# A change to a kernel

A Trainium2 kernel in raw Bass. Each change is traced through the code before it is run; then its result is given, and at the end why.

## The inputs

From the reference program:

~~~python
kernel_name = 'mk_seq_postln_d2_jaxref_r8_632a3b'
~~~

The reference program's inputs, by name, type and shape:

~~~text
L0_attn_x: float32 [1, 2048, 128]
L0_attn_qkv_w: float32 [128, 3072]
L0_attn_qkv_b: float32 [3072]
L0_attn_out_w: float32 [1024, 128]
L0_attn_out_b: float32 [128]
L0_ffn_wqkv: float32 [2, 128, 1536]
L0_ffn_q_scale: float32 [2, 64]
L0_ffn_k_scale: float32 [2, 64]
L0_ffn_wo: float32 [2, 512, 128]
L0_ffn_ln_g: float32 [2, 128]
L0_ffn_ln_b: float32 [2, 128]
L0_ffn_w1: float32 [2, 128, 682]
L0_ffn_b1: float32 [2, 682]
L0_ffn_w2: float32 [2, 341, 128]
L0_ffn_b2: float32 [2, 128]
L1_attn_mu_x: float32 [128]
L1_attn_W_x1: float32 [128, 160]
L1_attn_W_x2: float32 [128, 5, 32]
L1_attn_x_bias: float32 [5, 128]
L1_attn_W_r: float32 [128, 64]
L1_attn_W_w1: float32 [128, 64]
L1_attn_W_w2: float32 [64, 64]
L1_attn_b_w2: float32 [64]
L1_attn_W_k: float32 [128, 64]
L1_attn_W_v: float32 [128, 128]
L1_attn_W_g: float32 [128, 128]
L1_attn_u: float32 [16, 4]
L1_attn_gn_w: float32 [128]
L1_attn_gn_b: float32 [128]
L1_attn_W_o: float32 [128, 128]
L1_ffn_w_gate: int32 [384, 128]
L1_ffn_w_up: int32 [384, 128]
L1_ffn_w_down: int32 [128, 384]
~~~

## The kernel

This version passes the check below. Parts that the changes do not touch are left out, as marked.

~~~python
from contextlib import ExitStack
import numpy as np
import concourse.bass as bass
from concourse import mybir
ALU = mybir.AluOpType
ACT = mybir.ActivationFunctionType
AX = mybir.AxisListType.X
F32 = mybir.dt.float32
F16 = mybir.dt.float16
I32 = mybir.dt.int32
P = 128
D = 128
S = 2048
NT = S // P
CH = 512
NCH = S // CH
TPC = CH // P
LN_EPS = 1e-5
class Scope:
# ... lines 20 to 26 left out
    def sb(self, name, shape, dt=F32):
        return self.stack.enter_context(self.nc.sbuf_tensor(self.prefix + name, shape, dt, side=self.side))
    def ps(self, name, shape, dt=F32):
        return self.stack.enter_context(self.nc.psum_tensor(self.prefix + name, shape, dt))
    def sem(self, name):
        handle = self.nc.alloc_semaphore(name=self.prefix + name)
        Scope.used.append(handle)
        return handle
# ... lines 35 to 44 left out
def ge(eng, sem, value, alone=None):
    if isinstance(value, int):
        if value > 0:
            eng.wait_ge(sem, value)
# ... lines 49 to 52 left out
    eng.wait_ge(sem, value)
# ... lines 54 to 66 left out
def layernorm_block(nc, ln, name, rows, x_out):
    stats, mv, eps, std, rstd, shift = ln.stats, ln.mv, ln.eps, ln.std, ln.rstd, ln.shift
    ON_ACT, ON_POOL = 5, 3
    with Scope(nc, name) as sc:
        (eps_set, table_in, stats_done, var_done, std_done, rstd_done, shift_done, normed, normed_pool,
         normed_act) = (sc.sem(n) for n in ("eps_set", "table_in", "stats_done", "var_done", "std_done", "rstd_done",
                                            "shift_done", "normed", "normed_pool", "normed_act"))
        with nc.Block() as block:
            @block.vector
            def _(dve):
# ... lines 77 to 82 left out
                dve.wait_ge(std_done, 1)
                dve.reciprocal(rstd[:, :], std[:, :]).then_inc(rstd_done, 1)
                dve.wait_ge(rstd_done, 1)
                dve.scalar_tensor_tensor(shift[:, :], mv[:, :, 0], -1.0, rstd[:, :], ALU.mult,
                                         ALU.mult).then_inc(shift_done, 1)
                for t in range(ON_ACT + ON_POOL, NT):
                    dve.tensor_scalar(x_out[:, t, :], rows[:, t, :], mv[:, t, 0:1], rstd[:, t:t + 1],
                                      ALU.subtract, ALU.mult).then_inc(normed, 1)
            @block.gpsimd
            def _(pool):
                pool.wait_ge(rstd_done, 1)
                for t in range(ON_ACT, ON_ACT + ON_POOL):
                    pool.tensor_scalar(x_out[:, t, :], rows[:, t, :], mv[:, t, 0:1], rstd[:, t:t + 1],
                                       ALU.subtract, ALU.mult).then_inc(normed_pool, 1)
            @block.scalar
            def _(act):
                act.wait_ge(eps_set, 1)
                act.activation(std[:, 0:1], eps[:, :], ACT.Sqrt).then_inc(table_in, 1)
                act.wait_ge(table_in, 1)
                act.wait_ge(var_done, NT)
                act.activation(std[:, :], mv[:, :, 1], ACT.Sqrt, bias=eps[:, 0:1]).then_inc(std_done, 1)
                act.wait_ge(shift_done, 1)
                for t in range(ON_ACT):
                    act.activation(x_out[:, t, :], rows[:, t, :], ACT.Identity, scale=rstd[:, t:t + 1],
                                   bias=shift[:, t:t + 1]).then_inc(normed_act, 1)
def store_block(nc, x_sb, out_dram):
    with Scope(nc, "st_") as sc:
        stored = sc.sem("stored")
        with nc.Block() as block:
            @block.sync
            def _(sp):
                sp.dma_start(out_dram.rearrange("(t p) d -> p t d", p=P), x_sb[:, :, :]).then_inc(stored, 16)
                sp.wait_ge(stored, 16)
HEADS, HD = 16, 64
KT = NT
QC = NCH
SETS = 3
VW = HD + 1
LAST = HEADS - 1
PAIRS_A = KT // 2
TURNS = HEADS * QC
STEPS_A = TURNS * PAIRS_A
LAG = 3
RP, RW = 3, 4
LEAD_G = 6
LEAD_M = 12
W_COLS = 5 * HD
W_TURNED, W_QK, W_V = slice(2 * HD, 4 * HD), slice(0, 2 * HD), slice(4 * HD, 5 * HD)
EXP_SHIFT = 12 * float(np.log(2.0)) * HD ** 0.5
def phase_mha(nc, x_sb, ident, a, ln, local_scope, late_scope):
    with Scope(nc, "a_") as sc:
        attn = sc.sb("attn", [P, NT, HEADS * HD])
        mha_heads(nc, x_sb, ident, a, attn)
        late = LateWeights(late_scope, a)
        local = LocalWeights(local_scope, a)
        mha_out(nc, x_sb, ident, a, ln, attn, local, late)
    return local, late
def chunk(c):
    return slice(c * CH, (c + 1) * CH)
def mha_heads(nc, x_sb, ident, a, attn):
    with Scope(nc, "ah_") as sc:
        xh = sc.sb("xT_hi", [P, S], F16)
        xl = sc.sb("xT_lo", [P, S], F16)
        cos = sc.sb("cos", [P, S])
        sin = sc.sb("sin", [P, S])
        w32 = sc.sb("w_head", [P, W_COLS])
        wh = sc.sb("w_hi", [P, 2, W_COLS], F16)
        wl = sc.sb("w_lo", [P, 2, W_COLS], F16)
        bqk = sc.sb("bias_qk", [P, 2, HEADS])
        qa = sc.sb("q_hi_twice", [P, SETS, S], F16)
        ka = sc.sb("k_hi_lo", [P, SETS, S], F16)
        qb = sc.sb("max_q_lo", [P, SETS, S], F16)
        kb = sc.sb("one_k_hi", [P, SETS, S], F16)
# ... lines 156 to 163 stand in the diff
        pb = sc.sb("probs", [P, RP, 2, CH])
        ph = sc.sb("probs_hi", [P, RW, 2, CH], F16)
        pl = sc.sb("probs_lo", [P, RW, 2, CH], F16)
        rcp = sc.sb("rcp", [P, TPC])
        p_s = sc.ps("p_s", [P, 2, 2, CH])
        p_m = sc.ps("p_m", [P, 2, CH])
        p_o = sc.ps("p_o", [P, CH])
        p_a = sc.ps("p_a", [P, CH])
        (ident_in, w_in, bias_in, x_turned, xh_ready, xl_ready, v_ones, zeroed, consts, w_hi_done,
         w_split, turned_ready, proj_ready, rot_done, cos_done, r_done, hi_done, lo_done, spread, v_ready, vh_done,
         vl_done, m_ready, maxed, m_done, m_turned, mrow_ready, s_ready, exp_done, lo_pool, o_ready, rcp_done,
         o_free) = (sc.sem(n) for n in (
             "ident_in", "w_in", "bias_in", "x_turned", "xh_ready", "xl_ready", "v_ones", "zeroed", "consts",
             "w_hi_done", "w_split", "turned_ready", "proj_ready", "rot_done", "cos_done", "r_done",
             "hi_done", "lo_done", "spread", "v_ready", "vh_done", "vl_done", "m_ready", "maxed", "m_done", "m_turned",
             "mrow_ready", "s_ready", "exp_done", "lo_pool", "o_ready", "rcp_done", "o_free"))
        x_in = [sc.sem(f"x_in{c}") for c in range(NCH)]
        table_in = [sc.sem(f"table_in{c}") for c in range(NCH)]
        SPREAD = 6 * 16
        LAST_G = TURNS - 1
        def turned_bank(g):
            return p_s[:, g % 2, 0, :] if g < LEAD_G else p_a[:, :]
        def proj_bank(g):
            return p_s[:, g % 2, 1, :] if g < LEAD_G else p_a[:, :]
        def v_bank(g):
            return p_o if g < LEAD_G else p_a
        def v_tiles(g):
            return v_bank(g)[:, 0:TPC * HD].rearrange("p (t d) -> p t d", d=HD)
        with nc.Block() as block:
            @block.sync
            def _(sp):
                sp.dma_start(ident[:, :], a["ident"]).then_inc(ident_in, 16)
                for c in range(NCH):
                    sp.dma_start(x_sb[:, c * TPC:(c + 1) * TPC, :],
                                 a["x"][c * CH:(c + 1) * CH, :].rearrange("(t p) d -> p t d", p=P)).then_inc(x_in[c], 16)
                    if c == 0:
                        sp.dma_start(w32[:, :], a["w_heads"][0]).then_inc(w_in, 16)
                        sp.dma_start(bqk[:, :, :], a["b_qk"]).then_inc(bias_in, 16)
                    sp.dma_start(sin[:, chunk(c)], a["sin"][:, chunk(c)]).then_inc(table_in[c], 16)
                    sp.dma_start(cos[:, chunk(c)], a["cos"][:, chunk(c)]).then_inc(table_in[c], 16)
                sp.wait_ge(w_split, 1)
                sp.dma_start(w32[:, :], a["w_heads"][1]).then_inc(w_in, 16)
                for g in range(TURNS):
                    h, c = divmod(g, QC)
                    to, cs = h % SETS, chunk(c)
                    if c == 0 and 1 <= h < LAST:
# ... lines 210 to 222 stand in the diff
                    pool.wait_ge(w_in, 16 * (h + 1))
                    if h >= 2:
                        pool.wait_ge(v_ready, QC * (h - 1))
                    pool.tensor_copy(wh[:, h % 2, :], w32[:, :]).then_inc(w_hi_done, 1)
                    pool.wait_ge(w_hi_done, h + 1)
                    pool.tensor_tensor(wl[:, h % 2, :], w32[:, :], wh[:, h % 2, :], ALU.subtract).then_inc(w_split, 1)
                split_weights(0)
                pool.memset(vh[:, :, :, HD:VW], 1.0).then_inc(v_ones, 1)
                split_weights(1)
                for s in range(SETS):
                    pool.memset(kb[0:HD, s, :], 0.0).then_inc(zeroed, 1)
                    pool.memset(qb[0:HD, s, :], 0.0).then_inc(zeroed, 1)
                pool.wait_ge(zeroed, 2 * SETS)
                pool.memset(kb[0:1, :, :], 1.0).then_inc(zeroed, 1)
                for p in range(STEPS_A):
                    e, j = divmod(p, PAIRS_A)
                    pool.wait_ge(exp_done, p + 1)
                    pool.tensor_tensor(pl[:, p % RW, :, :], pb[:, p % RP, :, :], ph[:, p % RW, :, :],
                                       ALU.subtract).then_inc(lo_pool, 1)
                    if j == 3 and (e + 7) % QC == 0 and 2 <= (e + 7) // QC < HEADS:
                        split_weights((e + 7) // QC)
            @block.tensor
            def _(pe):
                pe.wait_ge(ident_in, 16)
                for c in range(NCH):
                    pe.wait_ge(x_in[c], 16)
                    if c >= 2:
                        pe.wait_ge(xl_ready, c - 1)
                    for t in range(TPC):
                        mm = pe.transpose(p_m[:, c % 2, t * P:(t + 1) * P], x_sb[:, c * TPC + t, :], ident[:, :])
                    mm.then_inc(x_turned, 1)
                pe.wait_ge(consts, 1)
                def project(out, g, which, ready):
                    h, c = divmod(g, QC)
                    w, cs = h % 2, chunk(c)
                    if c == 0:
                        pe.wait_ge(w_split, h + 1)
                    if h == 0:
                        pe.wait_ge(xl_ready, c + 1)
                    pe.matmul(out, wh[:, w, which], xh[:, cs], start=True, stop=False)
                    pe.matmul(out, wl[:, w, which], xh[:, cs], start=False, stop=False)
                    pe.matmul(out, wh[:, w, which], xl[:, cs], start=False, stop=True).then_inc(ready, 1)
                def project_v(g):
                    h, c = divmod(g, QC)
                    w = h % 2
                    for t in range(TPC):
                        o = v_bank(g)[:, t * HD:(t + 1) * HD]
                        ts = slice((c * TPC + t) * P, (c * TPC + t + 1) * P)
                        pe.matmul(o, xh[:, ts], wh[:, w, W_V], start=True, stop=False)
                        pe.matmul(o, xh[:, ts], wl[:, w, W_V], start=False, stop=False)
                        mm = pe.matmul(o, xl[:, ts], wh[:, w, W_V], start=False, stop=True)
                    mm.then_inc(v_ready, 1)
                def early(g):
                    if g >= 2:
                        pe.wait_ge(rot_done, g - 1)
                    project(turned_bank(g), g, W_TURNED, turned_ready)
                    if g >= 2:
                        pe.wait_ge(lo_done, g - 1)
                    project(proj_bank(g), g, W_QK, proj_ready)
                def early_v(g):
                    if g >= 1:
                        pe.wait_ge(vl_done, g)
                    project_v(g)
                def maxima(q, halves=(0, 1)):
                    e, i = divmod(q, PAIRS_A)
                    n, c = divmod(e, QC)
                    t, half = divmod(i, 2)
                    s, rows = n % SETS, slice((c * TPC + t) * P, (c * TPC + t + 1) * P)
                    if c == 0 and i == 0 and 0 in halves:
                        pe.wait_ge(spread, SPREAD * QC * (n + 1))
                    for b in halves:
                        if q >= 1:
                            pe.wait_ge(maxed, 2 * q - 1 + b)
                        pe.matmul(p_m[:, b, :], qa[:, s, rows], ka[:, s, chunk(2 * half + b)], start=True,
                                  stop=True).then_inc(m_ready, 1)
                def turn_max(e):
                    pe.wait_ge(m_done, e + 1)
                    for t in range(TPC):
                        mm = pe.matmul(p_a[0:1, t * P:(t + 1) * P], negm[:, t:t + 1], identh[:, :], start=True,
                                       stop=True)
                    mm.then_inc(m_turned, 1)
                def scores(p):
                    e, j = divmod(p, PAIRS_A)
                    n, c = divmod(e, QC)
                    s = n % SETS
                    if p >= 2:
                        pe.wait_ge(exp_done, p - 1)
                    for i in range(2):
                        ks = slice((2 * j + i) * P, (2 * j + i + 1) * P)
                        pe.matmul(p_s[:, p % 2, i, :], ka[:, s, ks], qa[:, s, chunk(c)], start=True, stop=False)
                        mm = pe.matmul(p_s[:, p % 2, i, :], kb[:, s, ks], qb[:, s, chunk(c)], start=False, stop=True)
                    mm.then_inc(s_ready, 1)
                def weigh(p, k):
                    e, j = divmod(p, PAIRS_A)
                    s, kt = e // QC % SETS, 2 * j + k
                    if k == 0:
                        if j == 0 and e >= 1:
                            pe.wait_ge(o_free, e)
                        pe.wait_ge(lo_pool, p + 1)
                    for i in range(TPC):
                        o = p_o[:, i * VW:(i + 1) * VW]
                        hi_i = ph[:, p % RW, k, i * P:(i + 1) * P]
                        lo_i = pl[:, p % RW, k, i * P:(i + 1) * P]
                        pe.matmul(o, hi_i, vh[:, s, kt, :], start=(kt == 0 and i == 0), stop=False,
                                  skip_group_check=True)
                        pe.matmul(o[:, 0:HD], hi_i, vl[:, s, kt, :], start=False, stop=False,
                                  skip_group_check=True)
                        mm = pe.matmul(o, lo_i, vh[:, s, kt, :], start=False, stop=(kt == KT - 1),
                                       skip_group_check=True)
                    if kt == KT - 1:
                        mm.then_inc(o_ready, 1)
                for g in range(LEAD_G - 1):
                    early(g)
                    if g >= 1:
                        early_v(g - 1)
                early_v(LEAD_G - 2)
                for q in range(PAIRS_A):
                    maxima(q)
                turn_max(0)
                early(LEAD_G - 1)
                early_v(LEAD_G - 1)
                for q in range(PAIRS_A, LEAD_M):
                    maxima(q)
                pe.wait_ge(lo_done, LEAD_G)
                pe.wait_ge(vl_done, LEAD_G)
                pe.wait_ge(zeroed, 2 * SETS + 1)
                pe.wait_ge(v_ones, 1)
                for p in range(STEPS_A):
                    e, j = divmod(p, PAIRS_A)
                    g = e + LEAD_G
                    if j == 0:
                        pe.wait_ge(mrow_ready, e + 1)
                    scores(p)
                    if p + LEAD_M < STEPS_A:
                        maxima(p + LEAD_M, (0,))
                    if p >= LAG:
                        weigh(p - LAG, 0)
                    if p + LEAD_M < STEPS_A:
                        maxima(p + LEAD_M, (1,))
                    if j == 0 and g <= LAST_G:
                        pe.wait_ge(vl_done, g)
                        project(turned_bank(g), g, W_TURNED, turned_ready)
                    if j == 1 and g <= LAST_G:
                        pe.wait_ge(rot_done, g + 1)
                        project(proj_bank(g), g, W_QK, proj_ready)
                    if j == 5 and e + 1 < TURNS:
                        if g <= LAST_G:
                            pe.wait_ge(lo_done, g + 1)
                        turn_max(e + 1)
                    if j == 6 and g <= LAST_G:
                        pe.wait_ge(mrow_ready, e + 2)
                        project_v(g)
                    if p >= LAG:
                        weigh(p - LAG, 1)
                for p in range(STEPS_A - LAG, STEPS_A):
                    for k in range(2):
                        weigh(p, k)
            @block.scalar
# ... lines 381 to 389 stand in the diff
                    act.activation(vh[:, h % SETS, c * TPC:(c + 1) * TPC, 0:HD], v_tiles(g),
                                   ACT.Copy).then_inc(vh_done, 1)
                def max_row(e):
                    n, c = divmod(e, QC)
                    act.wait_ge(m_turned, e + 1)
                    act.activation(qb[0:1, n % SETS, chunk(c)], p_a[0:1, :], ACT.Copy,
                                   bias=EXP_SHIFT).then_inc(mrow_ready, 1)
                for c in range(NCH):
                    act.wait_ge(x_turned, c + 1)
                    act.activation(xh[:, chunk(c)], p_m[:, c % 2, :], ACT.Copy).then_inc(xh_ready, 1)
                act.wait_ge(v_ones, 1)
                for g in range(LEAD_G - 1):
                    high(g)
                    if g >= 1:
                        high_v(g - 1)
                high_v(LEAD_G - 2)
                act.wait_ge(zeroed, 2 * SETS + 1)
                max_row(0)
                high(LEAD_G - 1)
                high_v(LEAD_G - 1)
                for p in range(STEPS_A):
                    e, j = divmod(p, PAIRS_A)
                    act.wait_ge(s_ready, p + 1)
                    act.activation(ph[:, p % RW, :, :], p_s[:, p % 2, :, :], ACT.Exp, scale=HD ** -0.5)
                    if p >= RP:
                        act.wait_ge(lo_pool, p - RP + 1)
                    act.activation(pb[:, p % RP, :, :], p_s[:, p % 2, :, :], ACT.Exp,
                                   scale=HD ** -0.5).then_inc(exp_done, 1)
                    if j == 5 and e + 1 < TURNS:
                        max_row(e + 1)
            @block.vector
            def _(dve):
                def rotate_sin(g):
                    h, c = divmod(g, QC)
                    dve.wait_ge(turned_ready, g + 1)
                    if g < QC:
                        dve.wait_ge(table_in[c], 32)
                    if g >= 1:
                        dve.wait_ge(r_done, g)
                    dve.scalar_tensor_tensor(rot[:, :], turned_bank(g), bqk[:, 1, h:h + 1], sin[:, chunk(c)], ALU.add,
                                             ALU.mult).then_inc(rot_done, 1)
                def rotate_cos(g):
                    h, c = divmod(g, QC)
                    dve.wait_ge(proj_ready, g + 1)
                    dve.scalar_tensor_tensor(proj_bank(g), proj_bank(g), bqk[:, 0, h:h + 1], cos[:, chunk(c)], ALU.add,
                                             ALU.mult).then_inc(cos_done, 1)
                def rotate_sum(g):
                    dve.wait_ge(cos_done, g + 1)
                    dve.wait_ge(rot_done, g + 1)
# ... lines 439 to 451 stand in the diff
                    dve.tensor_copy(vh[:, h % SETS, c * TPC:(c + 1) * TPC, 0:HD], v_tiles(g)).then_inc(vh_done, 1)
                def low_v(g):
                    h, c = divmod(g, QC)
                    dve.wait_ge(vh_done, g + 1)
                    dve.tensor_tensor(vl[:, h % SETS, c * TPC:(c + 1) * TPC, :], v_tiles(g),
                                      vh[:, h % SETS, c * TPC:(c + 1) * TPC, 0:HD], ALU.subtract).then_inc(vl_done, 1)
                def reduce_max(q, halves=(0, 1)):
                    e, i = divmod(q, PAIRS_A)
                    t, half = divmod(i, 2)
                    if i == 0 and e >= 1 and 0 in halves:
                        dve.wait_ge(m_done, e)
                    for b in halves:
                        dve.wait_ge(m_ready, 2 * q + b + 1)
                        dve.tensor_reduce(part[:, t, 2 * half + b:2 * half + b + 1], p_m[:, b, :], AX,
                                          ALU.max).then_inc(maxed, 1)
                def negate_max(e):
                    dve.wait_ge(maxed, 2 * PAIRS_A * (e + 1))
                    if e >= 1:
                        dve.wait_ge(m_turned, e)
                    dve.tensor_reduce(negm[:, :], part[:, :, :], AX, ALU.max, negate=True).then_inc(m_done, 1)
                def normalise(e):
                    n, c = divmod(e, QC)
                    dve.wait_ge(o_ready, e + 1)
                    o = p_o[:, 0:TPC * VW].rearrange("p (t w) -> p t w", w=VW)
                    dve.reciprocal(rcp[:, :], o[:, :, HD]).then_inc(rcp_done, 1)
                    dve.wait_ge(rcp_done, e + 1)
                    dve.tensor_tensor(attn[:, c * TPC:(c + 1) * TPC, n * HD:(n + 1) * HD], o[:, :, 0:HD],
                                      rcp[:, :].unsqueeze(2).to_broadcast([P, TPC, HD]), ALU.mult).then_inc(o_free, 1)
                dve.wait_ge(ident_in, 16)
                dve.tensor_copy(identh[:, :], ident[:, :]).then_inc(consts, 1)
                for c in range(NCH):
                    dve.wait_ge(xh_ready, c + 1)
                    dve.tensor_tensor(xl[:, chunk(c)], p_m[:, c % 2, :], xh[:, chunk(c)],
                                      ALU.subtract).then_inc(xl_ready, 1)
                dve.wait_ge(bias_in, 16)
                for g in range(LEAD_G - 1):
                    rotate_sin(g)
                    rotate_cos(g)
                    rotate_sum(g)
                    if g >= 1:
                        low(g - 1)
                        low_v(g - 1)
                low(LEAD_G - 2)
                low_v(LEAD_G - 2)
                for q in range(PAIRS_A):
                    reduce_max(q)
                negate_max(0)
                rotate_sin(LEAD_G - 1)
                rotate_cos(LEAD_G - 1)
                rotate_sum(LEAD_G - 1)
                low(LEAD_G - 1)
                low_v(LEAD_G - 1)
                for q in range(PAIRS_A, LEAD_M):
                    reduce_max(q)
# ... lines 506 to 515 stand in the diff
                        if j == 1:
                            rotate_cos(g)
                        if j == 2:
                            rotate_sum(g)
                        if j == 4:
                            low(g)
                    if p + LEAD_M < STEPS_A:
                        reduce_max(p + LEAD_M, (1,))
                    if j == 3 and e + 1 < TURNS:
                        negate_max(e + 1)
                    if g <= LAST_G:
                        if j == 3:
                            high(g)
                        if j == 7:
                            high_v(g)
                            low_v(g)
                normalise(TURNS - 1)
def mha_out(nc, x_sb, ident, a, ln, attn, local, late):
    IC = HEADS * HD // P
    with Scope(nc, "ao_") as sc:
        wo = sc.sb("wo", [P, IC, D])
        bo = sc.sb("bo", [P, 1, D])
        bv = sc.sb("bias_v", [P, IC])
        bvw = sc.sb("bias_v_wide", [P, IC, P])
        bias = sc.sb("bias", [P, 1, D])
        xb = sc.sb("x_plus_bias", [P, NT, D])
        aT = sc.sb("attnT", [P, 2, IC, P])
        rows = sc.sb("rows", [P, NT, D])
        p_t = sc.ps("p_t", [P, 2, 2, CH])
        p_y = sc.ps("p_y", [P, 2, CH])
        p_b = sc.ps("p_b", [P, CH])
        widened, bias_turned, bias_done = (sc.sem(n) for n in ("widened", "bias_turned", "bias_done"))
        w_in, biased, turned, copied_a, copied_b, y_ready, rows_ready = (
            sc.sem(n) for n in ("w_in", "biased", "turned", "copied_a", "copied_b", "y_ready", "rows_ready"))
        with nc.Block() as block:
            @block.sync
            def _(sp):
                sp.dma_start(bo[:, :, :], a["b_o"]).then_inc(w_in, 16)
                sp.dma_start(bv[:, :], a["b_v"]).then_inc(w_in, 16)
                sp.dma_start(wo[:, :, :], a["wo_a"].rearrange("(c p) d -> p c d", p=P)).then_inc(w_in, 16)
                local.start(sp)
                late.start(sp)
            @block.tensor
            def _(pe):
                def turn(t):
                    if t >= 2:
                        pe.wait_ge(copied_a, t - 1)
                        pe.wait_ge(copied_b, t - 1)
                    for c in range(IC):
                        mm = pe.transpose(p_t[:, t % 2, c // 4, (c % 4) * P:(c % 4 + 1) * P],
                                          attn[:, t, c * P:(c + 1) * P], ident[:, :])
                    mm.then_inc(turned, 1)
                turn(0)
                pe.wait_ge(widened, 1)
                for c in range(IC):
                    mm = pe.matmul(p_b[:, 0:D], bvw[:, c, :], wo[:, c, :], start=(c == 0), stop=(c == IC - 1))
                mm.then_inc(bias_turned, 1)
                for t in range(NT):
                    if t + 1 < NT:
                        turn(t + 1)
                    pe.wait_ge(copied_a, t + 1)
                    pe.wait_ge(copied_b, t + 1)
                    if t >= 2:
                        pe.wait_ge(rows_ready, t - 1)
                    for c in range(IC):
                        mm = pe.matmul(p_y[:, t % 2, 0:D], aT[:, t % 2, c, :], wo[:, c, :], start=(c == 0),
                                       stop=(c == IC - 1))
                    mm.then_inc(y_ready, 1)
            @block.scalar
            def _(act):
                for t in range(NT):
                    act.wait_ge(turned, t + 1)
                    if t >= 2:
                        act.wait_ge(y_ready, t - 1)
                    act.activation(aT[:, t % 2, 0:4, :], p_t[:, t % 2, 0, :].rearrange("p (c t) -> p c t", t=P),
                                   ACT.Copy).then_inc(copied_a, 1)
# ... lines 592 to 656 left out
HEADS_B, DH, WINDOW = 8, 64, 64
INNER = HEADS_B * DH
# ... lines 659 to 677 left out
class LocalWeights:
    QUARTER = NT // 4
    def __init__(self, sc, a):
# ... lines 681 to 690 left out
        self.wqh = sc.sb("wqkv_hi", [P, 3 * INNER], F16)
        self.wql = sc.sb("wqkv_lo", [P, 3 * INNER], F16)
# ... lines 693 to 734 left out
    def prepare(self, dve, l, ident, made):
# ... lines 736 to 744 left out
        dve.tensor_tensor(self.wql[:, :], self.wqkv[:, l, :], self.wqh[:, :], ALU.subtract).then_inc(made, 1)
        self.scale_table(dve, l, 0, made)
def phase_local(nc, x_sb, ident, ln, lw):
    with Scope(nc, "b_") as sc:
        x0 = sc.sb("x_in", [P, NT, D])
        h_tok = sc.sb("h_tok", [P, NT + 1, D])
        with Scope(nc, "bi_") as si:
            kept = si.sem("kept")
# ... lines 753 to 772 left out
def shift_block(nc, name, x_sb, h_tok, meanwhile=None):
    H = D // 2
    with Scope(nc, name) as sc:
        shifted = sc.sem("shifted")
        first_zeroed, made = sc.sem("first_zeroed"), sc.sem("made")
# ... lines 778 to 789 left out
def local_attention(nc, l, x_sb, h_tok, ident, lw):
    with Scope(nc, f"ba{l}_") as sc:
# ... lines 792 to 794 left out
        hTh = sc.sb("hT_hi", [P, 2, KEYS], F16)
        hTl = sc.sb("hT_lo", [P, 2, KEYS], F16)
# ... lines 797 to 806 left out
        vah = sc.sb("v_a_hi", [P, 4, INNER], F16)
        val = sc.sb("v_a_lo", [P, 4, INNER], F16)
        vbh = sc.sb("v_b_hi", [WINDOW, 4, INNER], F16)
        vbl = sc.sb("v_b_lo", [WINDOW, 4, INNER], F16)
# ... lines 811 to 814 left out
        ptah = sc.sb("probsT_a_hi", [P, HEADS_B, P], F16)
        ptal = sc.sb("probsT_a_lo", [P, HEADS_B, P], F16)
        ptbh = sc.sb("probsT_b_hi", [WINDOW, HEADS_B, P], F16)
        ptbl = sc.sb("probsT_b_lo", [WINDOW, HEADS_B, P], F16)
# ... lines 819 to 827 left out
        (hTh_ready, vah_done, vbh_done, pth_done, tab_ready, mask_ready, hs_ready, hT_turned, hT_carry, hT_ready,
         qk_ready, squared, t_done, ssq_done, t3_done, clamped, rinv_done, roped, q_turned, k_turned, qT_ready,
         kT_ready, kT_carry, va_ready, va_done, vb_ready, vb_done, s_ready, max_done, exp_done, pt_turned, pt_done,
         o_ready, rcp_done, at_ready, at_turned, atT_ready, y_ready, x_updated) = (sc.sem(n) for n in (
# ... lines 832 to 836 left out
        with nc.Block() as block:
# ... lines 838 to 882 left out
            def _(pe):
                pe.wait_ge(lw.qkv_in[l], 32)
                pe.wait_ge(mask_ready, 2)
                def split_matmul(out, buf, tokens, which):
                    cs = slice(which * INNER, (which + 1) * INNER)
                    pe.matmul(out, hTh[:, buf, tokens], wqh[:, cs], start=True, stop=False)
                    pe.matmul(out, hTh[:, buf, tokens], wql[:, cs], start=False, stop=False)
                    return pe.matmul(out, hTl[:, buf, tokens], wqh[:, cs], start=False, stop=True)
# ... lines 891 to 914 left out
                def step(j, u):
# ... lines 916 to 971 left out
                    if live(j, 4):
# ... lines 973 to 976 left out
                        for h in range(HEADS_B):
                            cs = slice(h * DH, (h + 1) * DH)
                            parts = ((ptah, vah), (ptah, val), (ptal, vah), (ptbh, vbh), (ptbh, vbl), (ptbl, vbh))
                            for i, (p, v) in enumerate(parts):
                                mm = pe.matmul(p_o[:, cs], p[:, h, :], v[:, b, cs], start=(i == 0), stop=(i == 5))
# ... lines 982 to 984 left out
            def _(act):
                def high_probs(t, g, tail):
# ... lines 987 to 989 left out
                    act.activation(dst[:, GRP * g:GRP * g + GRP, :],
                                   p_p[0:rows, :].rearrange("p (h t) -> p h t", h=GRP), ACT.Copy,
# ... lines 992 to 1000 left out
                def step(j, u):
                    if live(j, 0):
# ... lines 1003 to 1005 left out
                        act.activation(hTh[:, u % 2, WINDOW:KEYS], p_v[:, 0:P], ACT.Copy).then_inc(hTh_ready, 1)
                    if live(j, 4):
                        high_probs(j - 4, 0, 0)
                    if live(j, 2):
# ... lines 1010 to 1012 left out
                        act.activation(qT[:, v % 2, :, :], p_q[:, :].rearrange("p (c t) -> p c t", c=PAIRS),
                                       ACT.Copy).then_inc(qT_ready, 1)
                        ge(act, k_turned, t + 1)
                        ge(act, kT_carry, t)
                        act.activation(kT[:, v % 2, :, WINDOW:KEYS], p_k[:, :].rearrange("p (c t) -> p c t", c=PAIRS),
                                       ACT.Copy).then_inc(kT_ready, 1)
                    if live(j, 5):
# ... lines 1020 to 1022 left out
                        act.activation(atT[:, :, :], p_x[:, :].rearrange("p (c t) -> p c t", c=PAIRS),
                                       ACT.Copy, scale=1.0 / PROB_SCALE).then_inc(atT_ready, 1)
# ... lines 1025 to 1028 left out
                    if live(j, 1):
                        ge(act, va_ready, j)
                        ge(act, o_ready, j - 4)
                        act.activation(vah[:, (u - 1) % 4, :], p_v[:, :], ACT.Copy).then_inc(vah_done, 1)
# ... lines 1033 to 1039 left out
                    if live(j, 1):
                        ge(act, vb_ready, j)
                        act.activation(vbh[:, (u - 1) % 4, :], p_v[0:WINDOW, :], ACT.Copy).then_inc(vbh_done, 1)
# ... lines 1043 to 1048 left out
            def _(dve):
                dve.nop().then_inc(mask_ready, 2)
                def low_probs(t, g, tail):
                    ge(dve, pth_done, 4 * t + 2 * g + tail + 1)
                    rows = WINDOW if tail else P
                    hi, dst = (ptbh, ptbl) if tail else (ptah, ptal)
                    hs_ = slice(GRP * g, GRP * g + GRP)
                    dve.scalar_tensor_tensor(dst[:, hs_, :], p_p[0:rows, :].rearrange("p (h t) -> p h t", h=GRP),
                                             PROB_SCALE, hi[:, hs_, :], ALU.mult, ALU.subtract).then_inc(pt_done, 1)
                def low_v(t, u, hi, lo, hi_done, lo_done, rows):
                    ge(dve, hi_done, t + 1)
                    dve.tensor_tensor(lo[:, u % 4, :], p_v[0:rows, :], hi[:, u % 4, :],
                                      ALU.subtract).then_inc(lo_done, 1)
# ... lines 1062 to 1082 left out
                def step(j, u):
# ... lines 1084 to 1095 left out
                    if live(j, 0):
                        ge(dve, hTh_ready, j + 1)
                        dve.tensor_tensor(hTl[:, u % 2, WINDOW:KEYS], p_v[:, 0:P], hTh[:, u % 2, WINDOW:KEYS],
                                          ALU.subtract).then_inc(hT_ready, 1)
# ... lines 1100 to 1133 left out
def geglu(nc, l, x_sb, h_tok, ident, lw):
# ... lines 1135 to 1138 left out
    with Scope(nc, f"bg{l}_") as sc:
# ... lines 1140 to 1148 left out
        ones_set, turned, hT_ready, ag_ready, gelu_done, hidden, y_ready, x_updated = (
            sc.sem(n) for n in ("ones_set", "turned", "hT_ready", "ag_ready", "gelu_done", "hidden",
# ... lines 1151 to 1234 left out
def rwkv_mix(nc, x_sb, ident, a, late, xi, tw, g_sb, g_th):
    GATE = a["ww1"].shape[1]
    with Scope(nc, "cm_") as sc:
# ... lines 1238 to 1250 left out
        (x_transposed, pad_set, xT_ready, delta_ready, z_ready, low_ready, tanh_low, mu_ready, tmp_ready,
         mixed, tw_ready, tw_done, g_ready, g_done) = (sc.sem(n) for n in (
             "x_transposed", "pad_set", "xT_ready", "delta_ready", "z_ready", "low_ready", "tanh_low",
             "mu_ready", "tmp_ready", "mixed", "tw_ready", "tw_done", "g_ready", "g_done"))
        with nc.Block() as block:
            @block.tensor
            def _(pe):
# ... lines 1258 to 1264 left out
                for c in range(NCH):
# ... lines 1266 to 1281 left out
                    cs = slice(c * CH, (c + 1) * CH)
# ... lines 1283 to 1286 left out
                    pe.matmul(p_tw[0:GATE, :], ww1[:, :], xi[:, 1, cs], start=True, stop=True).then_inc(tw_ready, 1)
# ... lines 1288 to 1294 left out
            def _(act):
                for c in range(NCH):
                    act.wait_ge(x_transposed, c + 1)
                    act.activation(xTp[:, 1 + c * CH:1 + (c + 1) * CH], p_x[:, c % 2, :],
                                   ACT.Copy).then_inc(xT_ready, 1)
                for c in range(NCH):
# ... lines 1301 to 1306 left out
                    cs = slice(c * CH, (c + 1) * CH)
                    act.wait_ge(tw_ready, c + 1)
                    act.activation(tw[:, cs], p_tw[0:GATE, :], ACT.Tanh).then_inc(tw_done, 1)
                    act.wait_ge(g_ready, c + 1)
                    act.activation(g_th[:, cs], p_g[:, :], ACT.Tanh, scale=0.5).then_inc(g_done, 1)
                    act.activation(g_sb[:, cs], p_g[:, :], ACT.Copy).then_inc(g_done, 1)
            @block.vector
            def _(dve):
# ... lines 1315 to 1317 left out
                def delta_z(c):
                    dve.wait_ge(xT_ready, c + 1)
                    dve.tensor_tensor(delta[:, c * CH:(c + 1) * CH], xTp[:, c * CH:(c + 1) * CH],
                                      xTp[:, 1 + c * CH:1 + (c + 1) * CH], ALU.subtract).then_inc(delta_ready, 1)
# ... lines 1322 to 1347 left out
def rwkv_scan(nc, a, late, xi, tw, o_sb):
# ... lines 1349 to 1354 left out
    with Scope(nc, "cs_") as sc:
# ... lines 1356 to 1367 left out
        (w_ready, k_ready, v_ready, r_ready, exp_done, dec_done, v_done, kv_done, scanned, m_done, pr_done,
         zeroed, carried, o_ready, o_done) = (sc.sem(n) for n in (
             "w_ready", "k_ready", "v_ready", "r_ready", "exp_done", "dec_done", "v_done", "kv_done",
             "scanned", "m_done", "pr_done", "zeroed", "carried", "o_ready", "o_done"))
        with nc.Block() as block:
            @block.tensor
            def _(pe):
# ... lines 1375 to 1384 left out
                for n in range(STEPS):
                    c, h = divmod(n, HCH)
                    cs, rs = slice(c * CH, (c + 1) * CH), slice(h * P, (h + 1) * P)
                    if n >= 1:
                        pe.wait_ge(exp_done, n)
                    pe.matmul(p_w[:, :], ww2[:, rs], tw[:, cs], start=True, stop=True).then_inc(w_ready, 1)
                    if n >= 1:
                        pe.wait_ge(v_done, n)
                    pe.matmul(p_v[:, :], w[:, 2, rs], xi[:, V_, cs], start=True, stop=True).then_inc(v_ready, 1)
                    if n >= 1:
                        pe.wait_ge(kv_done, n)
                    pe.matmul(p_k[:, :], w[:, 1, rs], xi[:, K_, cs], start=True, stop=True).then_inc(k_ready, 1)
                    if n >= 1:
                        pe.wait_ge(pr_done, n)
                    pe.matmul(p_r[:, :], w[:, 0, rs], xi[:, R_, cs], start=True, stop=True).then_inc(r_ready, 1)
# ... lines 1400 to 1403 left out
            def _(act):
                act.wait_ge(late.scan_in, late.SCAN)
                for n in range(STEPS):
# ... lines 1407 to 1413 left out
                    act.wait_ge(v_ready, n + 1)
                    if n >= 2:
                        act.wait_ge(kv_done, n - 1)
                    act.activation(v_sb[:, n % 2, :], p_v[:, :], ACT.Copy).then_inc(v_done, 1)
                    if h == HCH - 1:
                        c = n // HCH
                        if c >= 1:
                            act.wait_ge(o_ready, HCH * c)
                            act.activation(o_sb[:, (c - 1) * CH:c * CH], p_o[:, (c - 1) % 2, :],
                                           ACT.Copy).then_inc(o_done, 1)
                act.wait_ge(o_ready, STEPS)
                act.activation(o_sb[:, (NCH - 1) * CH:], p_o[:, (NCH - 1) % 2, :], ACT.Copy).then_inc(o_done, 1)
            @block.vector
            def _(dve):
# ... lines 1428 to 1430 left out
                for n in range(STEPS):
# ... lines 1432 to 1443 left out
                    dve.scalar_tensor_tensor(m[:, n % 2, :], kv[:, n % 2, :], cols[:, 1, h:h + 1],
                                             st[:, h, c % 2, 0:CH], ALU.mult, ALU.add).then_inc(m_done, 1)
                    dve.wait_ge(m_done, n + 1)
# ... lines 1447 to 1450 left out
def rwkv_out(nc, x_sb, ident, ln, late, o_sb, g_sb, g_th):
    NG = NT * HEADS_C
    wo, gn = late.wo, late.gn
    with Scope(nc, "co_") as sc:
# ... lines 1455 to 1467 left out
        (step, squared, ssq_done, std_done, gated, transposed, oT_ready, y_ready, rows_ready) = (
            sc.sem(n) for n in ("dve_step", "squared", "ssq_done", "std_done", "gated", "transposed",
# ... lines 1470 to 1472 left out
        with nc.Block() as block:
            @block.vector
            def _(dve):
# ... lines 1476 to 1480 left out
                dve.tensor_tensor(heads(oc), heads(o_sb), mean[:, :].unsqueeze(2).to_broadcast([P, NG, V_C]),
                                  ALU.subtract).then_inc(step, 1)
# ... lines 1483 to 1499 left out
                for c in range(NCH):
                    cs = slice(c * CH, (c + 1) * CH)
                    dve.scalar_tensor_tensor(oc[:, cs], sq[:, cs], 0.5, gate[:, cs], ALU.mult,
# ... lines 1503 to 1509 left out
            def _(act):
# ... lines 1511 to 1514 left out
                for c in range(NCH):
                    act.wait_ge(transposed, c + 1)
                    act.activation(oT[:, c * CH:(c + 1) * CH], p_t[:, c % 2, :], ACT.Copy).then_inc(oT_ready, 1)
# ... lines 1518 to 1537 left out
def phase_int_ffn(nc, x_sb, ident, a, ln, late):
# ... lines 1539 to 1542 left out
    with Scope(nc, "d_") as sc:
# ... lines 1544 to 1556 left out
        w_ready, x_transposed, xT_ready, gate_up, tanh_done, act_done, hidden, y_ready, rows_ready = (
            sc.sem(n) for n in names)
        with nc.Block() as block:
# ... lines 1560 to 1591 left out
            def _(act):
                for c in range(NCH):
                    act.wait_ge(x_transposed, c + 1)
                    act.activation(xT[:, c * CH:(c + 1) * CH], p_x[:, c % 2, :], ACT.Copy).then_inc(xT_ready, 1)
# ... lines 1596 to 1659 left out
def _rotation_tables():
    f = np.float32
    half = HD // 2
# ... lines 1663 to 1666 left out
def _layouts(i):
# ... lines 1668 to 1670 left out
    w = i["L0_attn_qkv_w"].reshape(D, 3, HEADS, HD)
    order = np.concatenate([np.arange(0, HD, 2), np.arange(1, HD, 2)])
    turned = np.roll(order, HD // 2)
    a["w_heads"] = c(np.concatenate([w[:, 0][..., order], w[:, 1][..., order], w[:, 0][..., turned],
                                     w[:, 1][..., turned], w[:, 2]], -1).transpose(1, 0, 2))
    b = i["L0_attn_qkv_b"].reshape(3, HEADS, HD)
    a["b_qk"] = c(np.stack([np.concatenate([b[0][:, o], b[1][:, o]], -1).T for o in (order, turned)], 1))
    a["b_v"] = c(b[2].reshape(HEADS * HD // P, P).T)
# ... lines 1679 to 1725 left out
~~~

## The check

Each version is built for the chip and then run in the instruction-level simulator with its race detector on. The run must end, and the outputs must be finite and agree with the reference within bounds. A version can fail by a data race, a semaphore race, a deadlock, NaN or inf, wrong values, a read of memory that it has not written, or a refusal by the build. The simulator fills memory that was never written with NaN and refuses most reads of bytes that still belong to an earlier tile.

## Change 1, to the kernel above

~~~diff
--- before.py
+++ after.py
@@ -156,8 +156,8 @@
         vh = sc.sb("v_hi", [P, SETS, KT, VW], F16)
         vl = sc.sb("v_lo", [P, SETS, KT, HD], F16)
         rot = sc.sb("rot_sin", [P, CH])
-        hi = sc.sb("hi", [P, CH], F16)
-        lo = sc.sb("lo", [P, CH], F16)
+        hi = sc.sb("hi", [P, 2, CH], F16)
+        lo = sc.sb("lo", [P, 2, CH], F16)
         part = sc.sb("part_max", [P, TPC, 4])
         negm = sc.sb("neg_max", [P, TPC], F16)
         identh = sc.sb("ident_f16", [P, P], F16)
@@ -210,13 +210,13 @@
                         sp.wait_ge(w_split, h + 1)
                         sp.dma_start(w32[:, :], a["w_heads"][h + 1]).then_inc(w_in, 16)
                     sp.wait_ge(hi_done, g + 1)
-                    sp.dma_start(ka[0:HD, to, cs], hi[HD:P, :]).then_inc(spread, 16)
-                    sp.dma_start(kb[HD:P, to, cs], hi[HD:P, :]).then_inc(spread, 16)
-                    sp.dma_start(qa[0:HD, to, cs], hi[0:HD, :]).then_inc(spread, 16)
-                    sp.dma_start(qa[HD:P, to, cs], hi[0:HD, :]).then_inc(spread, 16)
+                    sp.dma_start(ka[0:HD, to, cs], hi[HD:P, g % 2, :]).then_inc(spread, 16)
+                    sp.dma_start(kb[HD:P, to, cs], hi[HD:P, g % 2, :]).then_inc(spread, 16)
+                    sp.dma_start(qa[0:HD, to, cs], hi[0:HD, g % 2, :]).then_inc(spread, 16)
+                    sp.dma_start(qa[HD:P, to, cs], hi[0:HD, g % 2, :]).then_inc(spread, 16)
                     sp.wait_ge(lo_done, g + 1)
-                    sp.dma_start(ka[HD:P, to, cs], lo[HD:P, :]).then_inc(spread, 16)
-                    sp.dma_start(qb[HD:P, to, cs], lo[0:HD, :]).then_inc(spread, 16)
+                    sp.dma_start(ka[HD:P, to, cs], lo[HD:P, g % 2, :]).then_inc(spread, 16)
+                    sp.dma_start(qb[HD:P, to, cs], lo[0:HD, g % 2, :]).then_inc(spread, 16)
             @block.gpsimd
             def _(pool):
                 def split_weights(h):
@@ -381,9 +381,9 @@
             def _(act):
                 def high(g):
                     act.wait_ge(r_done, g + 1)
-                    if g >= 1:
-                        act.wait_ge(spread, SPREAD * g)
-                    act.activation(hi[:, :], proj_bank(g), ACT.Copy).then_inc(hi_done, 1)
+                    if g >= 2:
+                        act.wait_ge(spread, SPREAD * (g - 1))
+                    act.activation(hi[:, g % 2, :], proj_bank(g), ACT.Copy).then_inc(hi_done, 1)
                 def high_v(g):
                     h, c = divmod(g, QC)
                     act.wait_ge(v_ready, g + 1)
@@ -439,13 +439,13 @@
                     dve.tensor_tensor(proj_bank(g), proj_bank(g), rot[:, :], ALU.add).then_inc(r_done, 1)
                 def high(g):
                     dve.wait_ge(r_done, g + 1)
-                    dve.wait_ge(spread, SPREAD * g)
-                    dve.tensor_copy(hi[:, :], proj_bank(g)).then_inc(hi_done, 1)
+                    dve.wait_ge(spread, SPREAD * (g - 1))
+                    dve.tensor_copy(hi[:, g % 2, :], proj_bank(g)).then_inc(hi_done, 1)
                 def low(g):
                     dve.wait_ge(hi_done, g + 1)
-                    if g >= 1:
-                        dve.wait_ge(spread, SPREAD * g)
-                    dve.tensor_tensor(lo[:, :], proj_bank(g), hi[:, :], ALU.subtract).then_inc(lo_done, 1)
+                    if g >= 2:
+                        dve.wait_ge(spread, SPREAD * (g - 1))
+                    dve.tensor_tensor(lo[:, g % 2, :], proj_bank(g), hi[:, g % 2, :], ALU.subtract).then_inc(lo_done, 1)
                 def high_v(g):
                     h, c = divmod(g, QC)
                     dve.wait_ge(v_ready, g + 1)
@@ -506,10 +506,10 @@
                 for p in range(STEPS_A):
                     e, j = divmod(p, PAIRS_A)
                     g = e + LEAD_G
+                    if j == 3 and e >= 1:
+                        normalise(e - 1)
                     if p + LEAD_M < STEPS_A:
                         reduce_max(p + LEAD_M, (0,))
-                    if j == 3 and e >= 1:
-                        normalise(e - 1)
                     if g <= LAST_G:
                         if j == 0:
                             rotate_sin(g)
~~~

### Trace

**Step 1. The diff in order.**
- Hunk 1: `hi` and `lo` grow from `[P, CH]` to `[P, 2, CH]` F16, in SBUF.
- Hunk 2: the six SP spread DMAs read slot `g % 2`. The semaphore `spread` and the destinations `ka`, `kb`, `qa`, `qb` are unchanged.
- Hunk 3: ACT `high` writes slot `g % 2`. Its wait goes from `SPREAD * g` for g>=1 to `SPREAD * (g - 1)` for g>=2.
- Hunk 4: DVE `high` and `low` get the same slot and the same weaker wait.
- Hunk 5: DVE `normalise(e - 1)` at j==3 moves ahead of `reduce_max(p + LEAD_M, (0,))`. It touches `o_ready`, `rcp`, `p_o`, `attn` and `o_free`.

**Step 2. Space.** Growth is 2 x 1024 = 2048 bytes per partition. The sum of the visible tensors:
- `xh`, `xl`, `cos`, `sin`: 24576.
- `w32`, `wh`, `wl`: 3840; `bqk`: 128.
- `qa`, `ka`, `qb`, `kb`: 49152.
- `vh`: 6240; `vl`: 6144; `rot`: 2048; `hi` and `lo`: 4096.
- `part`, `negm`, `identh`, `rcp`: 344.
- `pb`: 12288; `ph` and `pl`: 16384.
- `attn`: 65536; `x_sb` and `ident`: about 8704.

That comes to 199480 bytes, against about 208 KiB (212992). The allocations of `ln` are left out but would have to exceed 13 KiB to matter. Space looks sufficient.

**Step 3. Operand legality and slots.** `hi[:, g % 2, :]` is `[P, 512]` F16 in SBUF, and `proj_bank(g)` is `[P, 512]` fp32 in PSUM. Shapes match and `low` has only one PSUM input. The DMA sources `hi[HD:P, g % 2, :]` are 64 partitions by 512 elements, as are the destinations. Writer and reader of turn g both use parity g, so g=0 uses slot 0, g=1 slot 1, g=2 slot 0. Nothing unwritten is read: `hi_done` g+1 and `lo_done` g+1 precede the DMAs.

**Step 4. The moved `normalise`: can it deadlock?** At DVE step p = 8e+3 it waits `o_ready` >= e. The last weigh of e-1 is p = 8e-1, k=1, which PE issues at its step 8e+2, after `maxima(8e+14, (1,))`. That maxima waits `maxed` >= 2q with q = 8e+14, supplied by the half-1 reduction of q-1, done at DVE step 8e+1. The weigh waits `lo_pool` >= 8e, which needs `exp_done` 8e, produced by ACT from `s_ready` 8e. PE's step j=1 waits `rot_done` g+1, made by DVE at j==0. None of these needs the half-0 reduction of step 8e+3, so no cycle forms.

With real numbers at e=1: DVE at p=11 waits `o_ready` 1, and PE's step 10 emits it after `maxed` 44, reached at DVE step 9. At e=63, p=507, `reduce_max` is already off because 519 >= 512, and only `normalise(62)` remains. PE then waits `o_free` e at step 8e+3, which the earlier placement only hastens.

**Step 5. The moved `normalise`: data.** It reads the `p_o` bank after `o_ready`. The next PE write there is `weigh` j=0, which waits `o_free`. `rcp` is guarded by `rcp_done` e+1. `p_m` belongs to `reduce_max` and is a different bank. The move closes clean.

**Step 6. What `spread` counts before the change.** Each turn adds 6 x 16 = 96, and SP never waits on `spread`. In the old code `high(g)` waited 96g, the full total of turns 0..g-1. Turn g's DMAs need `hi_done` g+1, so nothing beyond 96g could have been issued at that point. The wait could be met only by all the DMAs it named. The old wait in `low(g)` was already satisfied through `hi_done`.

**Step 7. What it counts now, first trips.** `high(0)` and `high(1)` have no spread wait. SP issues turn 0's six DMAs, then passes `wait_ge(hi_done, 2)` and issues turn 1's four `hi` DMAs, and after `lo_done` 2 its two `lo` DMAs. Turn 0's may still be in flight. ACT `high(2)` then runs `act.wait_ge(spread, SPREAD * (g - 1))`, that is >= 96, meant to say turn 0's six DMAs have read slot 0.

Can turn 1's increments fill that 96? The total available is up to 192. If turn 0's `qb[HD:P, ...]` DMA from `lo[0:HD, 0, :]` lacks some of its 16 while one DMA of turn 1 has posted 16, the count reaches 96. Does SP queue order close this? The DMA page of the Trainium skill says completion is not FIFO per issuing engine. It also says two in-flight DMAs sharing a semaphore can let an earlier threshold pass early, since each engine posts separately. Does any other wait intervene? `high(2)` waits `r_done` 3, and that comes from `rotate_sum(2)`, PE projections and `lo_done` 1. None depends on a DMA completion of turn 0. Nothing closes it.

**Step 8. Consequence for data.** `low(2)` writes `lo` slot 0 after the same ambiguous 96. The write can overlap turn 0's read of `lo[.., 0, :]`, and `high(2)` can likewise overlap a read of `hi` slot 0. This is a data race that follows from the ambiguous semaphore.

**Step 9. A middle trip and the last.** At g=6, DVE `high(6)` waits 480 for turns 0..4 while turn 5's DMAs can add up to 96 more. At g=63 it waits 5952 with turn 62's in flight. The pattern is the same throughout.

**Step 10. The other waiter, `maxima`.** PE waits `SPREAD * QC * (n + 1)`, which is 384 for n=0 and covers turns 0..3. `high(4)` used to demand 384 before turn 4's DMAs could be issued. It now demands 288, so turn 4's DMAs can be in flight beside turn 3's. The 384 can be met with part of turn 3's `ka` or `qa` data missing. This is a second wait that different increments can meet. The PE read of `qa`/`ka` would then be unordered with the DMA writes.

**Step 11. Is the shared use harmless elsewhere?** `w_in` has its second DMA behind `w_split`, `table_in[c]` waits the full 32 of its pair, and `x_in` is one semaphore per chunk. In those places each threshold is a full total; only `spread` has lost that property.

**Step 12. Weighing.** The moved `normalise`, the operands and the space hold. The fault is the one-turn-behind threshold on a single cumulative DMA semaphore, first at `high(2)` waiting for 96 while turn 1's increments are unordered with it, then at `maxima(0)` waiting for 384. The ambiguous wait precedes any slot overwrite it should protect, so a semaphore race ranks ahead of the data race on `hi`/`lo`. Values may well come out right under ordinary timing, but the detector is expected to object to the wait.

Verdict before the run: it fails with a semaphore race (chance of passing: 8 in 100).

### Result

The version failed with a semaphore race.

~~~text
SemaphoreRace: Activation (I-21075) waits for semaphore $118 ah_spread >= 96, which can be met by SP (I-70) (incremented it to 16), SP (I-71) (incremented it to 32), SP (I-72) (incremented it to 48), SP (I-73) (incremented it to 64), SP (I-75) (incremented it to 80), SP (I-76) (incremented it to 96) and also by SP (I-75) (incremented it to 80), SP (I-76) (incremented it to 96), SP (I-78) (incremented it to 112), SP (I-79) (incremented it to 128), SP (I-80) (incremented it to 144), SP (I-81) (incremented it to 160): on hardware the wait may pass after either.
~~~

## Trying a fix

Step 7 found this fault: in `high(2)` the Activation wait on `ah_spread` for 96 counts turn 0's six DMAs, SP I-70 to I-76, but turn 1's, I-78 to I-81, can meet it. Step 10's PE wait for 384 in `maxima` has the same slip. A semaphore per slot parity makes both thresholds full totals.

~~~diff
--- before.py
+++ after.py
@@ -171,13 +171,14 @@
         p_a = sc.ps("p_a", [P, CH])
         (ident_in, w_in, bias_in, x_turned, xh_ready, xl_ready, v_ones, zeroed, consts, w_hi_done,
-         w_split, turned_ready, proj_ready, rot_done, cos_done, r_done, hi_done, lo_done, spread, v_ready, vh_done,
+         w_split, turned_ready, proj_ready, rot_done, cos_done, r_done, hi_done, lo_done, v_ready, vh_done,
          vl_done, m_ready, maxed, m_done, m_turned, mrow_ready, s_ready, exp_done, lo_pool, o_ready, rcp_done,
          o_free) = (sc.sem(n) for n in (
              "ident_in", "w_in", "bias_in", "x_turned", "xh_ready", "xl_ready", "v_ones", "zeroed", "consts",
              "w_hi_done", "w_split", "turned_ready", "proj_ready", "rot_done", "cos_done", "r_done",
-             "hi_done", "lo_done", "spread", "v_ready", "vh_done", "vl_done", "m_ready", "maxed", "m_done", "m_turned",
+             "hi_done", "lo_done", "v_ready", "vh_done", "vl_done", "m_ready", "maxed", "m_done", "m_turned",
              "mrow_ready", "s_ready", "exp_done", "lo_pool", "o_ready", "rcp_done", "o_free"))
         x_in = [sc.sem(f"x_in{c}") for c in range(NCH)]
         table_in = [sc.sem(f"table_in{c}") for c in range(NCH)]
+        spread = [sc.sem(f"spread{b}") for b in range(2)]
         SPREAD = 6 * 16
         LAST_G = TURNS - 1
@@ -211,11 +212,11 @@
                         sp.dma_start(w32[:, :], a["w_heads"][h + 1]).then_inc(w_in, 16)
                     sp.wait_ge(hi_done, g + 1)
-                    sp.dma_start(ka[0:HD, to, cs], hi[HD:P, g % 2, :]).then_inc(spread, 16)
-                    sp.dma_start(kb[HD:P, to, cs], hi[HD:P, g % 2, :]).then_inc(spread, 16)
-                    sp.dma_start(qa[0:HD, to, cs], hi[0:HD, g % 2, :]).then_inc(spread, 16)
-                    sp.dma_start(qa[HD:P, to, cs], hi[0:HD, g % 2, :]).then_inc(spread, 16)
+                    sp.dma_start(ka[0:HD, to, cs], hi[HD:P, g % 2, :]).then_inc(spread[g % 2], 16)
+                    sp.dma_start(kb[HD:P, to, cs], hi[HD:P, g % 2, :]).then_inc(spread[g % 2], 16)
+                    sp.dma_start(qa[0:HD, to, cs], hi[0:HD, g % 2, :]).then_inc(spread[g % 2], 16)
+                    sp.dma_start(qa[HD:P, to, cs], hi[0:HD, g % 2, :]).then_inc(spread[g % 2], 16)
                     sp.wait_ge(lo_done, g + 1)
-                    sp.dma_start(ka[HD:P, to, cs], lo[HD:P, g % 2, :]).then_inc(spread, 16)
-                    sp.dma_start(qb[HD:P, to, cs], lo[0:HD, g % 2, :]).then_inc(spread, 16)
+                    sp.dma_start(ka[HD:P, to, cs], lo[HD:P, g % 2, :]).then_inc(spread[g % 2], 16)
+                    sp.dma_start(qb[HD:P, to, cs], lo[0:HD, g % 2, :]).then_inc(spread[g % 2], 16)
             @block.gpsimd
             def _(pool):
@@ -290,5 +291,6 @@
                     s, rows = n % SETS, slice((c * TPC + t) * P, (c * TPC + t + 1) * P)
                     if c == 0 and i == 0 and 0 in halves:
-                        pe.wait_ge(spread, SPREAD * QC * (n + 1))
+                        for par in range(2):
+                            pe.wait_ge(spread[par], SPREAD * (QC // 2) * (n + 1))
                     for b in halves:
                         if q >= 1:
@@ -383,5 +385,5 @@
                     act.wait_ge(r_done, g + 1)
                     if g >= 2:
-                        act.wait_ge(spread, SPREAD * (g - 1))
+                        act.wait_ge(spread[g % 2], SPREAD * (g // 2))
                     act.activation(hi[:, g % 2, :], proj_bank(g), ACT.Copy).then_inc(hi_done, 1)
                 def high_v(g):
@@ -440,10 +442,10 @@
                 def high(g):
                     dve.wait_ge(r_done, g + 1)
-                    dve.wait_ge(spread, SPREAD * (g - 1))
+                    dve.wait_ge(spread[g % 2], SPREAD * (g // 2))
                     dve.tensor_copy(hi[:, g % 2, :], proj_bank(g)).then_inc(hi_done, 1)
                 def low(g):
                     dve.wait_ge(hi_done, g + 1)
                     if g >= 2:
-                        dve.wait_ge(spread, SPREAD * (g - 1))
+                        dve.wait_ge(spread[g % 2], SPREAD * (g // 2))
                     dve.tensor_tensor(lo[:, g % 2, :], proj_bank(g), hi[:, g % 2, :], ALU.subtract).then_inc(lo_done, 1)
                 def high_v(g):
~~~

Before `high(g)`, its parity holds exactly `g // 2` turns of 96, and turn g's DMAs follow through `hi_done`. `maxima` needs 192 * (n + 1) on each parity; later turns are ordered behind those totals by `high`. SBUF use is unchanged and one semaphore is added. The remaining risks are a semaphore limit in the left-out allocator and a hidden fault in the moved `normalise`; neither looks likely. Chance of passing: 90 in 100.

The patched version passed the check.

The run confirms the patched kernel in the simulator; it was not run on a chip. The patch cures the fault and keeps both slots, the one-turn-later reuse and the moved `normalise`, at the price of one more semaphore. The `maxima` hunk was not tested alone. The text before the patch says that I-78 to I-81 "can meet it", which needs a correction: those four supply only 64, and the message reaches 96 with I-75 and I-76 of turn 0 beside them. No other printed place needs the change.

## Why change 1 failed

A cumulative threshold on DMA increments names its DMAs only if every increment that it does not count is ordered after the wait, or after the increments that it does count. Before the change `high` waited `SPREAD * g`, the total of everything issued so far, and the next DMAs were ordered after that wait through `hi_done`.

The rule comes from the message and the DMA page of the Trainium skill, which says completion is not FIFO per issuing engine and reports stale data on trn2 from two in-flight DMAs sharing a semaphore. On a chip, a slot still being read could be overwritten; this was not run.

The trace in hindsight. Steps 7 and 10 decided the case and hold. The message shows a stronger mix than Step 7's example: four DMAs of turn 1 instead of one. The run stopped at `high(2)`, so it reported neither the second ambiguous wait of Step 10, in `maxima`, nor the data race of Step 8. The patched version closes both, with 192 on each of `spread[0]` and `spread[1]` for head 0 and a full total per slot. It keeps the moved `normalise` and the larger buffers, so the conclusions of Steps 2, 4 and 5 hold in the simulator. Step 2 rested on the left-out allocations of `ln`.

To carry over. When a DMA source buffer gains a second slot and its reuse wait is loosened by one turn, check whether the next turn's DMAs increment the same semaphore. If they do and nothing orders them behind the wait or behind the counted increments, the threshold no longer names its DMAs, and every other waiter on that semaphore needs the same recount.
